# A change to a kernel

A Trainium2 kernel in raw Bass. Each change is traced through the code before it is run; then its result is given, and at the end why.

## The inputs

From the reference program:

~~~python
kernel_name = 'mk_conv_preact_d2_conv_nchw128_1a9ae1'
~~~

The reference program's inputs, by name, type and shape:

~~~text
x: float32 [16, 128, 64, 64]
L0_conv_g_pos: float32 [3, 128, 128, 3, 3]
L0_conv_g_neg: float32 [3, 128, 128, 3, 3]
L0_conv_bias: float32 [128]
L0_conv_input_factor: float32 []
L0_conv_output_factor: float32 []
L1_conv_Wq: float32 [64, 128]
L1_conv_Wk: float32 [64, 128]
L1_conv_Wv: float32 [64, 128]
L1_conv_B: float32 [64, 64]
L1_conv_Wm: float32 [128, 64]
~~~

## The kernel

This version passes the check below. Parts that the changes do not touch are left out, as marked.

~~~python
from contextlib import ExitStack
import concourse.bass as bass
from concourse import mybir
ALU = mybir.AluOpType
ACT = mybir.ActivationFunctionType
F32 = mybir.dt.float32
F16 = mybir.dt.float16
I16 = mybir.dt.int16
P = 128
B, H, W = 16, 64, 64
NP = 3
IC = 64
GROUP = 4
EPS = 1e-5
ROWS = 16
NG = H // ROWS
PX = ROWS * W
HALF = PX // 2
TILES = ROWS // 4
HPX = 2 * PX
HALVES = 2
STEPS = HALVES * NP
SLOTS = 6 * STEPS
RING = 4
# ... lines 25 to 40 stand in the diff
X_MOMENTS = 15
COMBINE = (20, 0)
DOUBLE = (17, 35)
RESIDUAL = (23, 8)
BIAS = (17, 32)
X1_STATS = (26, 31, 8, 9)
X1_SPREAD = 12
X1_GROUP = 15
LOW = (28, 33, 8, 11)
X1_MOMENTS = 15
LEVEL = (17, 19, 20, 24)
QUANTISE = (18, 20, 21, 25)
SQUARE = (19, 21, 24, 26)
CUBIC = (20, 22, 27, 33)
TRANSFORM = (26, 29, 3, 11)
HIGH = (30, 32, 6, 14)
LAST_ORDER = (("keys_values", 0), ("keys_values", 1), ("sums", 0), ("keys_values", 2), ("sums", 1),
              ("keys_values", 3), ("queries", 0), ("sums", 2), ("queries", 1), ("sums", 3), ("queries", 2),
              ("mix", 0), ("queries", 3), ("mix", 1), ("mix", 2), ("mix", 3))
LEVELS = 127.0
C = 0.6 / LEVELS
ALPHA = 0.1 * C * C
WSCALE = 64.0
STEP = 2.0 ** -8
CSCALE = 4.0
PRODUCTS = 6
KAPPA = C * 0.01 / STEP / CSCALE
CLIP = 16.0 / STEP
ROOT = (KAPPA * ALPHA) ** 0.5
def conv_layers_kernel(nc, x, g_pos, g_neg, bias, in_factor, out_factor, Wq, Wk, Wv, Bm, Wm, out):
    x_v = x.rearrange("b c h w -> c b (h w)")
    out_v = out.rearrange("b c h w -> c b (h w)")
    gp_v = g_pos.rearrange("i o c y x -> o i (c y x)")
    gn_v = g_neg.rearrange("i o c y x -> o i (c y x)")
    ctx = ExitStack()
    with ctx:
        def sb(name, shape, dt=F32):
            return ctx.enter_context(nc.sbuf_tensor(name, shape, dt))
        def sem(name):
            return ctx.enter_context(nc.semaphore(name))
        xr = [sb(f"xr{i}", [P, H * W]) for i in range(RING)]
        f = sb("f", [P, H + 2, W])
        T = sb("T", [P, 2, 3, H // 4, 2, W], F16)
        shared = sb("shared", [P, NP * 4 * 3 * P + 4 * 3 * P])
        y2 = [shared[:, k * PX:(k + 1) * PX] for k in range(2)]
        pieces = [shared[:, 4 * PX + k * HALF:4 * PX + (k + 1) * HALF] for k in range(4)]
        t32 = sb("t32", [P, 3, TILES, 2, W])
        WH = sb("WH", [P, NP, 3, PRODUCTS, P], F16)
        WL = sb("WL", [P, NP, 3, PRODUCTS, P], F16)
        q16 = [sb(f"q16{i}", [P, PX], I16) for i in range(2)]
# ... lines 91 to 158 left out
        last_pair = ctx.enter_context(nc.psum_tensor("L", [P, 2, HALF], F32))
        L = [last_pair[:, i, :] for i in range(2)]
# ... lines 161 to 171 left out
        consts_made = sem("consts_made")
# ... lines 173 to 219 left out
        totalled = [sem("totalled0"), sem("totalled1")]
        averaged = [sem("averaged0"), sem("averaged1")]
        spread = [sem("spread0"), sem("spread1")]
        grouped = [sem("grouped0"), sem("grouped1")]
        gstats = [sem("gstats0"), sem("gstats1")]
        gmean = [sem("gmean0"), sem("gmean1")]
        gvar = [sem("gvar0"), sem("gvar1")]
        pool_step = [sem("pool_step0"), sem("pool_step1")]
        scale_made = sem("scale_made")
        scale_ready = sem("scale_ready")
        z_scale = sem("z_scale")
        zf_ready = sem("zf_ready")
        z_made = sem("z_made")
        zl_ready = sem("zl_ready")
        zh_ready = sem("zh_ready")
        last_zf = sem("last_zf")
        last_zl = sem("last_zl")
        kv_ready = sem("kv_ready")
        exp_ready = sem("exp_ready")
        ekv_ready = sem("ekv_ready")
        nd_ready = sem("nd_ready")
        den_log = sem("den_log")
        guess_ready = sem("guess_ready")
        rec_ready = sem("rec_ready")
        refined = sem("refined")
        last_ratio = sem("last_ratio")
        q_ready = sem("q_ready")
        q_copied = sem("q_copied")
        weighted = sem("weighted")
        o_ready = sem("o_ready")
        mix_ready = sem("mix_ready")
        evicted = sem("evicted")
        y_added = [sem("y_added0"), sem("y_added1")]
        second_done = sem("second_done")
        def waits_apart(eng, *waits):
            values = [v if isinstance(v, int) else eng.to_reg(v) for _, v in waits]
            eng.wait_ge(consts_made, 1)
            for (s, _), v in zip(waits, values):
                eng.wait_ge(s, v)
        def turn_pair(n):
            return (A[0], A[1], last_pair)[min(n, 2)]
        def turned(n):
            return turn_pair(n)[:, :, :].rearrange("p a n -> p (a n)")[:, 0:PRODUCTS * P]
        def tap_weights(i):
            return gp[:, i * CK:(i + 1) * CK].rearrange("p (c y x) -> p x y c", y=3, x=3)
        PLACE = ((0, 0), (2, 0), (2, 1), (1, 0), (1, 1), (0, 1))
        block = ctx.enter_context(nc.Block())
        def f_rows(q):
            return f[:, 1 + q * ROWS:1 + (q + 1) * ROWS, :].rearrange("p r w -> p (r w)")
        def integers(q):
# ... lines 270 to 276 stand in the diff
            prev2, prev = images[:2]
            last = B - 1 if isinstance(p, int) and p >= B - 1 else None
            if prev2:
                table = TAIL if last and p - 2 == B - 2 else STEADY
                for k, at in enumerate(table[name]):
                    if at == slot + SLOTS:
                        return p - 2, 2, k
            if prev and (images[2] or not last):
                table = TAIL if last and p - 1 == B - 2 else STEADY
                for k, at in enumerate(table[name]):
                    if at == slot:
                        return p - 1, 3, k
            return None
        def phases(eng, phase):
            phase(0, 0, (False, False, True, True))
            phase(1, 1, (False, True, True, True))
            for p in range(2, 2 + RING):
                phase(p, p % RING, (True, True, True, True))
            with eng.Fori(2 + RING, B - 5, RING) as p:
                for k in range(RING):
                    phase(p + k, (2 + k) % RING, (True, True, True, True))
            phase(B - 2, (B - 2) % RING, (True, True, True, True))
            phase(B - 1, (B - 1) % RING, (True, True, True, False))
            phase(B, B % RING, (True, True, False, False))
        @block.sync
        def _(sp):
            def load(image, m, g):
                cols = slice(g * PX, (g + 1) * PX)
                sp.dma_start(xr[m][:, cols].rearrange("p (a n) -> p a n", a=1),
                             x_v[:, bass.ds(image, 1), cols]).then_inc(loaded[g], 16)
            def store(image, m, k):
                if isinstance(image, int) and image == B - 1:
                    sp.wait_ge(second_done, k + 1)
                else:
                    sp.wait_ge(y_added[k % 2], nth(image, 32, 16 * (k // 2) + 15))
                cols = slice(k * PX, (k + 1) * PX)
                sp.dma_start(out_v[:, bass.ds(image, 1), cols],
                             xr[m][:, cols].rearrange("p (a n) -> p a n", a=1)
                             ).then_inc(stored[k], 16)
            for g in range(NG):
                load(0, 0, g)
            for t, src in ((gp, gp_v), (gn, gn_v)):
                sp.dma_start(t[:, 0:CK], src[:, 0, :]).then_inc(g_loaded[0], 16)
            sp.dma_start(inf[:, :], in_factor.partition_broadcast(P)).then_inc(factors_loaded, 16)
            sp.dma_start(bcol[:, :], bias.rearrange("(c a) -> c a", a=1)).then_inc(factors_loaded, 16)
            sp.dma_start(outf[:, :], out_factor.partition_broadcast(P)).then_inc(factors_loaded, 16)
            for i in range(1, NP):
                sp.dma_start(gp[:, i * CK:(i + 1) * CK], gp_v[:, i, :]).then_inc(g_loaded[i], 16)
                sp.dma_start(gn[:, i * CK:(i + 1) * CK], gn_v[:, i, :]).then_inc(g_loaded[i], 16)
            sp.dma_start(wqk_in[0:IC, :], Wq).then_inc(small_loaded, 16)
# ... lines 327 to 337 left out
            def phase(p, m, images):
# ... lines 339 to 342 left out
                if isinstance(p, int) and p == 0:
                    sp.wait_ge(w_turned, 9)
                    sp.wait_ge(sums_made, NP)
                if isinstance(p, int) and p == 1:
                    sp.wait_ge(w_diff, NP)
                    sp.wait_ge(small_turned, 1)
                if nxt and not (isinstance(p, int) and p + 2 >= B):
# ... lines 350 to 356 left out
                if not cur:
                    for k in range(NG):
                        store(p - 1, (m + 3) % RING, k)
            phases(sp, phase)
            for k in range(NG):
                sp.wait_ge(stored[k], 16 * B)
        @block.tensor
        def _(pe):
            def turn_weights(i, y):
                if y == 0:
                    pe.wait_ge(sums_made, i + 1)
                d = tap_weights(i)
                n = i * 3 + y
                if n >= 3:
                    pe.wait_ge(w_done, n)
                bank = turned(n)
                for j in range(PRODUCTS):
                    src = d[:, 0 if j == 0 else 2, y, :] if j in (0, 5) else U[:, i, j - 1, y, :]
                    last = nc.tensor.matmul(bank[:, j * P:(j + 1) * P], src,
                                            (eye4 if j == 5 else ident)[:, :], start=True, stop=True)
                last.then_inc(w_turned, 1)
            def turn_small():
                pe.wait_ge(small_loaded, 16 * 7)
                pe.wait_ge(w_done, 9)
                nc.tensor.transpose(L[0][:, 0:P], wqk_in, ident[:, :])
                nc.tensor.transpose(L[0][:, P:P + IC], wv_in[0:IC, :], ident[0:IC, 0:IC])
                nc.tensor.transpose(L[1][:, 0:P], bm_in, ident[:, :])
                nc.tensor.transpose(L[1][:, P:2 * P], wm_in, ident[:, :]).then_inc(small_turned, 1)
            def taps(bank, plane, parity, h, j, fresh):
                pair, e = PLACE[j]
                tiles = slice(2 * h * TILES, 2 * (h + 1) * TILES)
                out = bank.rearrange("p (t w) -> p t w", w=W)
                for y, lo, hi in ((1, 0, W), (0, 1, W), (2, 0, W - 1)):
                    wh, wl = WH[:, plane, y, j, :], WL[:, plane, y, j, :]
                    th, tl = (T[:, part, pair, tiles, e, y - 1 + lo:y - 1 + hi] for part in range(2))
                    to = out[:, :, lo:hi]
                    nc.tensor.matmul(to, wh, th, start=fresh and y == 1, stop=False, skip_group_check=True)
                    nc.tensor.matmul(to, wh, tl, start=False, stop=False, skip_group_check=True)
                    done = nc.tensor.matmul(to, wl, th, start=False, stop=y == 2, skip_group_check=True)
                return done
            def others_read(p, slots, images):
                prev2, prev, cur, nxt = images
                for slot in slots:
                    if slot == X_GROUP and nxt:
                        pe.wait_ge(gvar[0], nth(p + 1, 1, 0))
                    if slot == X1_GROUP and prev:
                        pe.wait_ge(gvar[1], nth(p - 1, 1, 0))
                second_read(p, slots, images)
            def second_read(p, slots, images):
                for slot in slots:
# ... lines 407 to 413 stand in the diff
                prev2, prev, cur, nxt = images
                h, i = divmod(n, NP)
                if j == 2:
                    if i == 0:
                        pe.wait_ge(th_ready, nth(p, NP * NG, NP * (2 * h + 2) - 1))
                        pe.wait_ge(tl_ready, nth(p, NG, 2 * h + 1))
                    if not prev and h == 0:
                        pe.wait_ge(w_done, 3 * (i + 1))
                    if prev or n:
                        pe.wait_ge(m2_copied, nth(p, STEPS, n - 1))
                    if n:
                        others_read(p, range(6 * n - 6, 6 * n), images)
                    elif prev:
                        earlier = (not (isinstance(p, int) and p <= 2), prev2, True, True)
                        others_read(p - 1, range(SLOTS - 6, SLOTS), earlier)
                if j == 1 and (prev or n >= 2):
                    pe.wait_ge(rounded, nth(p, STEPS, n - 2))
                bank = (low_pair if j in (2, 4) else A[n % 2])[:, j // 3, :]
                done = taps(bank, i, parity, h, j, True)
                if j == 4:
                    done.then_inc(low_ready, 1)
                if j == 3:
                    done.then_inc(mid_ready, 1)
            def outer(p, parity, n, j):
                h, i = divmod(n, NP)
                if j == 0:
                    pe.wait_ge(mid_mixed, nth(p, STEPS, n))
                done = taps(A[n % 2][:, j // 5, :], i, parity, h, j, False)
                if j == 5:
                    done.then_inc(conv_ready, 1)
            def group_stats(which, image):
                pe.wait_ge(spread[which], nth(image, 1, 0))
                nc.tensor.matmul(low_pair[:, which, 0:GROUP + 1], gsum[:, :], gin[which][:, :],
                                 start=True, stop=True).then_inc(grouped[which], 1)
            def project(bank, cols, w, parts=range(3), crossed=False):
                high, low = (t[:, cols * IC:(cols + 1) * IC] for t in wqkv)
                for m in parts:
                    lhsT, rhs = ((high, zh[w]), (low, zh[w]), (high, zl[w]))[m]
                    for h in range(2):
                        src = rhs[:, h * HALF:(h + 1) * HALF]
                        out = bank[h * IC:(h + 1) * IC, :]
                        if crossed:
                            src = rhs.rearrange("p (r c n) -> p c r n", r=2, n=QUART)[:, h]
                            out = by_half(out)
                        last = nc.tensor.matmul(out, lhsT, src, start=m == 0, stop=m == 2, skip_group_check=True)
                return last
            def keys_values(image, k, w):
                pe.wait_ge(zh_ready, nth(image, NG, k))
                if isinstance(image, int) and image == 0 and k == 0:
# ... lines 463 to 468 stand in the diff
                    pe.wait_ge(last_zl, k // 2 + 1)
                elif isinstance(image, int) and image == B - 1:
                    pe.wait_ge(zl_ready, nth(image, 2 * NG, k))
                else:
                    pe.wait_ge(zl_ready, nth(image, 2 * NG, 2 * k + 1))
                project(banks[w][0], 1, w, (2,))
                project(banks[w][1], 2, w, (2,)).then_inc(kv_ready, 1)
            def numerator_denominator(image, k, w):
                waits_apart(pe, (ekv_ready, nth(image, NG, k)))
                for out, src in zip(sums[w], (ek[w], ekv[w])):
                    for c in range(2):
                        for r in range(2):
                            rows = slice(r * IC, (r + 1) * IC)
                            last = nc.tensor.matmul(out[c * IC:(c + 1) * IC, r, :], eb2[rows, rows],
                                                    src[rows, c * QUART:(c + 1) * QUART], start=True, stop=True)
                last.then_inc(nd_ready, 1)
            def queries():
                project(low_pair[:, 0, :], 0, 0, crossed=True).then_inc(q_ready, 1)
            def last_queries(k):
                pe.wait_ge(last_ratio, k + 1)
                project(banks[k][0], 0, k, crossed=True).then_inc(q_ready, 1)
            def mix(w, out):
                for part in range(2):
                    at = slice(part * QUART, (part + 1) * QUART)
                    for r in range(2):
                        rows = slice(r * IC, (r + 1) * IC)
                        for c in range(2):
                            cols = slice(c * IC, (c + 1) * IC)
                            last = nc.tensor.matmul(out[r][cols, at], wmf[rows, cols], rec[w][rows, at],
                                                    start=True, stop=True)
                last.then_inc(mix_ready, 1)
# ... lines 500 to 506 stand in the diff
                        others_read(p, range(6 * n, slot), images)
                    elif slot == 0:
                        pe.wait_ge(m2_copied, nth(p - 1, STEPS, STEPS - 1))
                        others_read(p - 1, range(SLOTS - 6, SLOTS), (True, True, True, False))
                    else:
                        others_read(p, range(slot), images)
                    if X_GROUP == slot and images[3]:
# ... lines 514 to 527 stand in the diff
                for slot in range(SLOTS):
                    n, place = divmod(slot, 6)
                    if cur and place < 4:
                        middle(p, m % 2, n, (2, 4, 1, 3)[place], images)
                    if place >= 4 and n == 0 and prev and cur:
                        outer(p - 1, 1 - m % 2, STEPS - 1, (0, 5)[place - 4])
                    if slot == 1 and not cur:
                        outer(p - 1, 1 - m % 2, STEPS - 1, 0)
                        outer(p - 1, 1 - m % 2, STEPS - 1, 5)
                    if place >= 4 and n > 0 and cur:
                        outer(p, m % 2, n - 1, (0, 5)[place - 4])
                    if not prev and slot in (2, 3, 4, 8, 9, 10):
                        turn_weights(1 + slot // 6, place - 2)
                    if not prev and slot == 13:
                        turn_small()
                    if slot == X_GROUP and nxt:
                        pe.wait_ge(m2_copied, nth(p, STEPS, n))
                        second_read(p, range(6 * n, slot), images)
                        group_stats(0, p + 1)
                    if slot == X1_GROUP and prev:
                        if cur:
                            pe.wait_ge(m2_copied, nth(p, STEPS, n))
                            second_read(p, range(6 * n, slot), images)
                        else:
                            second_read(p, range(slot), images)
                        group_stats(1, p - 1)
                    second_layer(p, slot, images)
                if not cur:
                    for stage, k in LAST_ORDER:
                        if stage == "keys_values":
                            keys_values(p - 1, k, k)
                        elif stage == "sums":
                            numerator_denominator(p - 1, k, k)
                        elif stage == "queries":
                            last_queries(k)
                        else:
                            pe.wait_ge(o_ready, nth(p - 1, NG, k))
                            mix(k, banks[k])
            pe.wait_ge(consts_made, 1)
            group_stats(0, 0)
            for y in range(3):
                turn_weights(0, y)
            phases(pe, phase)
        @block.scalar
        def _(act):
            def high_weights(i):
                for y in range(3):
                    n = 3 * i + y
                    act.wait_ge(w_turned, n + 1)
                    nc.scalar.copy(WH[:, i, y, :, :].rearrange("p j o -> p (j o)"), turned(n)).then_inc(w_high, 1)
# ... lines 578 to 585 left out
            def level(image, m, q):
# ... lines 587 to 589 left out
                if not (isinstance(image, int) and image == 0 and q < 2):
# ... lines 591 to 593 left out
            def cubic(image, q):
                b = q % 2
                act.wait_ge(quantised, nth(image, NG, q))
                if not (isinstance(image, int) and image == 0):
# ... lines 598 to 600 left out
            def rows_high(image, parity, g):
                act.wait_ge(t_ready, nth(image, NG, g))
                if not (isinstance(image, int) and image == 0):
# ... lines 604 to 626 left out
            def channel_stats(which, src, image, q, before):
                if q == 0:
                    if not (isinstance(image, int) and image == 0):
# ... lines 630 to 659 left out
                nc.scalar.copy(m2[:, :, :], low_pair[:, :, :]).then_inc(m2_copied, 1)
            def adc_round(p, n, first):
                h, i = divmod(n, NP)
                act.wait_ge(conv_ready, nth(p, STEPS, n))
                if not first or h:
                    act.wait_ge(first_done if i else summed, nth(p, HALVES, h - 1))
                nc.scalar.copy(u[i].rearrange("p (t k c) -> p k t c", k=4, c=W)[:, 0:4:3],
                               A[n % 2][:, :, :].rearrange("p e (t w) -> p e t w", w=W)).then_inc(rounded, 1)
            def double(p, h):
                act.wait_ge(rounded, nth(p, STEPS, NP * h))
                act.wait_ge(inner_made, nth(p, STEPS, NP * h))
                nc.scalar.activation(u[0], u[0], ACT.Identity, scale=2.0).then_inc(doubled, 1)
            def add_bias(p, m, h):
                xh = xr[m][:, h * HPX:(h + 1) * HPX]
                nc.scalar.activation(xh, xh, ACT.Identity, bias=bcol[:, :]).then_inc(biased, 1)
            def z_high(image, m, k, w):
                if k == 0:
                    act.wait_ge(z_scale, nth(image, 1, 0))
                nc.scalar.activation(zh[w], xr[m][:, k * PX:(k + 1) * PX], ACT.Identity,
                                     bias=bi2[:, :], scale=rs[1][:, :]).then_inc(zh_ready, 1)
            def z_split(image, m, k):
                if k == 0:
                    act.wait_ge(z_scale, nth(image, 1, 0))
                if k or not (isinstance(image, int) and image == 0):
                    act.wait_ge(zl_ready, nth(image, 2 * NG, 2 * k - 1))
                nc.scalar.activation(z32[:, :], xr[m][:, k * PX:(k + 1) * PX], ACT.Identity,
                                     bias=bi2[:, :], scale=rs[1][:, :]).then_inc(z_made, 1)
                act.wait_ge(z_made, nth(image, NG, k))
                if k or not (isinstance(image, int) and image == 0):
                    act.wait_ge(q_ready, nth(image, NG, k - 1))
                nc.scalar.copy(zh[0], z32[:, :]).then_inc(zh_ready, 1)
            def exponent(image, k, w):
                act.wait_ge(kv_ready, nth(image, NG, k))
                nc.scalar.activation(ek[w], banks[w][0], ACT.Exp, scale=1.0 / WSCALE).then_inc(exp_ready, 1)
            def guess(image, k, w):
                act.wait_ge(nd_ready, nth(image, NG, k))
                nc.scalar.activation(by_half(ek[w]), sums[w][0], ACT.Ln).then_inc(den_log, 1)
                act.wait_ge(den_log, nth(image, NG, k))
                nc.scalar.activation(rec[w], ek[w], ACT.Exp, scale=-1.0).then_inc(guess_ready, 1)
            def copy_queries(image, k):
                act.wait_ge(q_ready, nth(image, NG, k))
                nc.scalar.copy(q32, low_pair[:, 0, :]).then_inc(q_copied, 1)
            def evict(image, k):
                act.wait_ge(mix_ready, nth(image, NG, k))
                if k >= 2 or not (isinstance(image, int) and image == 0):
                    act.wait_ge(y_added[k % 2], nth(image, 32, 16 * (k // 2) - 1))
                nc.scalar.activation(y2[k % 2].rearrange("p (r c n) -> p c r n", r=2, n=QUART),
                                     low_pair[:, :, :].rearrange("p c (r n) -> p c r n", r=2), ACT.Identity,
                                     scale=1.0 / WSCALE).then_inc(evicted, 1)
            def second_layer(p, m, slot, images):
# ... lines 710 to 722 stand in the diff
            def phase(p, m, images):
                prev2, prev, cur, nxt = images
                first = not prev
                before, two_before, after = (m + 3) % RING, (m + 2) % RING, (m + 1) % RING
                for slot in range(SLOTS):
                    n, place = divmod(slot, 6)
                    if first and slot == 0:
                        level(0, 0, 3)
                    if first and slot == 1:
                        cubic(0, 3)
                    if place == 0 and n < 2 and prev and cur:
                        adc_round(p - 1, STEPS - 2 + n, False)
                    if not cur and slot in (0, 2):
                        adc_round(p - 1, STEPS - 2 + slot // 2, False)
                    if place == 0 and n >= 2 and cur:
                        adc_round(p, n - 2, first)
                    if place == 2 and cur:
                        copy_m2(p, n, first)
                    second_layer(p, m, slot, images)
                    if first and slot in (3, 9):
                        high_weights(1 + slot // 9)
                    if first and slot == 14:
                        small_weights()
                    if nxt and slot in X_STATS:
                        q = X_STATS.index(slot)
                        stats_x(p + 1, after, q, (0, p + 1, q - 1) if q else (1, p - 1, 1) if prev else (0, p, 3))
                    if not cur and slot == X1_STATS[2]:
                        last_stats(before)
                    if prev and cur and slot in X1_STATS[2:]:
                        q = X1_STATS.index(slot)
                        stats_x1(p - 1, before, q,
                                 (1, p - 1, 2) if q == 3 else (0, p + 1, 3) if nxt else (1, p - 1, 1))
                    if cur and slot in X1_STATS[:2]:
                        q = X1_STATS.index(slot)
                        stats_x1(p, m, q, (1, p, 0) if q else (1, p - 1, 3) if prev else (0, p + 1, 3))
                    if cur and slot in DOUBLE:
                        double(p, DOUBLE.index(slot))
                    if cur and slot in BIAS:
                        add_bias(p, m, BIAS.index(slot))
                    if cur and slot in HIGH[2:]:
                        rows_high(p, m % 2, HIGH.index(slot))
                    if nxt and slot in LEVEL:
                        level(p + 1, after, LEVEL.index(slot))
                    if nxt and slot in SQUARE:
                        cubic(p + 1, SQUARE.index(slot))
                    if nxt and slot in HIGH[:2]:
                        rows_high(p + 1, 1 - m % 2, HIGH.index(slot))
                if not cur and prev:
                    z_high(p - 1, before, 0, 0)
                    z_high(p - 1, before, 1, 1)
# ... lines 773 to 780 left out
            act.wait_ge(consts_made, 1)
# ... lines 782 to 797 left out
        def _(dve):
# ... lines 799 to 876 left out
            def group_moments(which, image):
# ... lines 878 to 880 left out
                waits_apart(dve, (gstats[which], nth(image, 1, 0)))
# ... lines 882 to 893 left out
            def mixed(p, slot):
# ... lines 895 to 897 left out
                return () if isinstance(p, int) and p == 0 else (p - 1, STEPS - 1)
            def transform(image, g, mixed):
                dve.wait_ge(f_ready, nth(image, NG, min(g + 1, NG - 1)))
                if not (isinstance(image, int) and image == 0 and g == 0):
                    dve.wait_ge(th_ready, nth(image, NP * NG, NP * g - 1))
                    dve.wait_ge(tl_ready, nth(image, NG, g - 1))
                if mixed:
                    dve.wait_ge(mid_mixed, nth(mixed[0], STEPS, mixed[1]))
# ... lines 906 to 933 left out
            def mix_middle(p, n, images):
# ... lines 935 to 945 left out
                elif prev:
# ... lines 947 to 983 left out
                nc.vector.tensor_scalar(u[2], u[2], CLIP, -CLIP, ALU.min, ALU.max).then_inc(clipped_last, 1)
                dve.wait_ge(summed, nth(p, HALVES, h))
                dve.wait_ge(clipped_last, nth(p, HALVES, h))
                nc.vector.tensor_tensor(u[1], u[1], u[2], ALU.add).then_inc(combined, 1)
                dve.wait_ge(combined, nth(p, HALVES, h))
                dve.wait_ge(biased, nth(p, HALVES, h))
                nc.vector.scalar_tensor_tensor(out=xh, in0=u[1], scalar=fin[:, :], in1=xh, op0=ALU.mult, op1=ALU.add
                                               ).then_inc(first_done, 1)
            def last_residual(m):
                p, h = B - 1, 1
                dve.wait_ge(rounded, nth(p, STEPS, NP * h + 2))
                dve.wait_ge(inner_made, nth(p, STEPS, NP * h + 2))
                dve.wait_ge(summed, nth(p, HALVES, h))
                dve.wait_ge(biased, nth(p, HALVES, h))
                for c in range(2):
                    cols = slice(c * PX, (c + 1) * PX)
                    xh = xr[m][:, (2 + c) * PX:(3 + c) * PX]
                    nc.vector.tensor_scalar(u[2][:, cols], u[2][:, cols], CLIP, -CLIP, ALU.min, ALU.max
                                            ).then_inc(clipped_last if c else tail_part, 1)
                    if c:
                        dve.wait_ge(clipped_last, nth(p, HALVES, h))
                    else:
                        dve.wait_ge(tail_part, 1)
                    nc.vector.tensor_tensor(u[1][:, cols], u[1][:, cols], u[2][:, cols], ALU.add
                                            ).then_inc(combined if c else tail_part, 1)
                    if c:
                        dve.wait_ge(combined, nth(p, HALVES, h))
                    else:
                        dve.wait_ge(tail_part, 2)
                    nc.vector.scalar_tensor_tensor(out=xh, in0=u[1][:, cols], scalar=fin[:, :], in1=xh,
                                                   op0=ALU.mult, op1=ALU.add).then_inc(first_done if c else tail_part, 1)
            def last_sums(m):
                count = 1.0 * PX
                dve.wait_ge(first_done, HALVES * B)
                for h in range(2):
                    at = 3 * PX + h * HALF
                    nc.vector.bn_stats(hst[:, h, :], xr[m][:, at:at + HALF]).then_inc(tail_stats, 1)
                dve.wait_ge(tail_stats, 2)
                nc.vector.bn_aggr(hmv[:, :], hst[:, 0:2, :].rearrange("p a b -> p (a b)")).then_inc(tail_stats, 1)
                dve.wait_ge(tail_stats, 3)
                nc.vector.tensor_scalar(hch[:, :], hmv[:, 0:1], shift[1][:, :], None, ALU.add).then_inc(tail_stats, 1)
                dve.wait_ge(tail_stats, 4)
                nc.vector.tensor_scalar(moments[1][:, 0, 3:4], hch[:, :], count, None, ALU.mult).then_inc(tail_moments, 1)
                nc.vector.scalar_tensor_tensor(out=hmv[:, 0:1], in0=hch[:, :], scalar=hch[:, :], in1=hmv[:, 1:2],
                                               op0=ALU.mult, op1=ALU.add).then_inc(tail_stats, 1)
                dve.wait_ge(tail_stats, 5)
                nc.vector.tensor_scalar(moments[1][:, 1, 3:4], hmv[:, 0:1], count, None, ALU.mult).then_inc(tail_moments, 1)
                dve.wait_ge(tail_moments, 2)
            def weighted_values(image, k, w):
                dve.wait_ge(exp_ready, nth(image, NG, k))
                nc.vector.scalar_tensor_tensor(out=ekv[w], in0=banks[w][1], scalar=1.0 / WSCALE, in1=ek[w],
                                               op0=ALU.mult, op1=ALU.mult).then_inc(ekv_ready, 1)
            def ratio(image, k, w):
                dve.wait_ge(q_copied, nth(image, NG, k))
                nc.vector.tensor_tensor(sums[w][1], sums[w][1], by_half(q32), ALU.mult).then_inc(weighted, 1)
                dve.wait_ge(guess_ready, nth(image, NG, k))
                nc.vector.tensor_tensor(sums[w][0], sums[w][0], by_half(rec[w]), ALU.mult).then_inc(rec_ready, 1)
                dve.wait_ge(rec_ready, nth(image, NG, k))
                nc.vector.scalar_tensor_tensor(out=by_half(rec[w]), in0=sums[w][0], scalar=2.0, in1=by_half(rec[w]),
                                               op0=ALU.subtract, op1=ALU.mult).then_inc(refined, 1)
                dve.wait_ge(refined, nth(image, NG, k))
                dve.wait_ge(weighted, nth(image, NG, k))
                nc.vector.scalar_tensor_tensor(out=by_half(rec[w]), in0=sums[w][1], scalar=-1.0 / WSCALE,
                                               in1=by_half(rec[w]), op0=ALU.mult, op1=ALU.mult).then_inc(o_ready, 1)
            def last_ratio_of(k):
                image = B - 1
                dve.wait_ge(guess_ready, nth(image, NG, k))
                nc.vector.tensor_tensor(sums[k][0], sums[k][0], by_half(rec[k]), ALU.mult).then_inc(rec_ready, 1)
                dve.wait_ge(rec_ready, nth(image, NG, k))
                nc.vector.scalar_tensor_tensor(out=by_half(rec[k]), in0=sums[k][0], scalar=2.0, in1=by_half(rec[k]),
                                               op0=ALU.subtract, op1=ALU.mult).then_inc(refined, 1)
                dve.wait_ge(refined, nth(image, NG, k))
                nc.vector.tensor_tensor(by_half(rec[k]), sums[k][1], by_half(rec[k]), ALU.mult).then_inc(last_ratio, 1)
            def last_gate(k):
                dve.wait_ge(q_ready, nth(B - 1, NG, k))
                dve.wait_ge(last_ratio, k + 1)
                nc.vector.scalar_tensor_tensor(out=rec[k], in0=banks[k][0], scalar=-1.0 / WSCALE, in1=rec[k],
                                               op0=ALU.mult, op1=ALU.mult).then_inc(o_ready, 1)
            def second_residual(image, m, k, w):
                dve.wait_ge(mix_ready, nth(image, NG, k))
                for h in range(2):
                    xh = xr[m][:, k * PX:(k + 1) * PX].rearrange("p (r c n) -> p c r n", r=2, n=QUART)[:, h]
                    last = nc.vector.scalar_tensor_tensor(out=xh, in0=by_half(banks[w][h]), scalar=1.0 / WSCALE,
                                                          in1=xh, op0=ALU.mult, op1=ALU.add)
                last.then_inc(second_done, 1)
            def last_z_low(image, m, k):
                z32 = (t32[:, :, :, :, :].rearrange("p j t e w -> p (j t e w)")[:, 0:PX],
                       duo_flat[:, 0:PX])[k // 2]
                dve.wait_ge(z_scale, nth(image, 1, 0))
                nc.vector.tensor_scalar(z32, xr[m][:, k * PX:(k + 1) * PX], rs[1][:, :], bi2[:, :],
                                        ALU.mult, ALU.add).then_inc(last_zf, 1)
                dve.wait_ge(last_zf, k // 2 + 1)
                dve.wait_ge(zh_ready, nth(image, NG, k))
                nc.vector.tensor_tensor(zl[k], z32, zh[k], ALU.subtract).then_inc(last_zl, 1)
            def second_layer(p, m, slot, images):
                at = second("KV_DVE", p, slot, images)
                if at:
                    weighted_values(at[0], at[2], 0)
                at = second("SUMS_DVE", p, slot, images)
                if at:
                    ratio(at[0], at[2], 0)
            def phase(p, m, images):
                prev2, prev, cur, nxt = images
                first = not prev
                before, two_before = (m + 3) % RING, (m + 2) % RING
                for slot in range(SLOTS):
# ... lines 1090 to 1105 left out
                    if cur and slot in TRANSFORM[2:]:
                        g = TRANSFORM.index(slot)
                        transform(p, g, mixed(p, slot))
# ... lines 1109 to 1129 left out
                    if nxt and slot in TRANSFORM[:2]:
                        transform(p + 1, TRANSFORM.index(slot), mixed(p, slot))
# ... lines 1132 to 1170 left out
        def _(pool):
# ... lines 1172 to 1187 left out
            nc.gpsimd.memset(mhalf[:, :], -0.5).then_inc(consts_made, 1)
            pool.wait_ge(consts_made, 1)
# ... lines 1190 to 1194 left out
            def inverse_std(which, image):
                s = pool_step[which]
                waits_apart(pool, (gvar[which], nth(image, 1, 0)))
# ... lines 1198 to 1200 left out
            def scale_x(image):
                inverse_std(0, image)
                pool.wait_ge(pool_step[0], nth(image, 2, 1))
                if not (isinstance(image, int) and image == 0):
# ... lines 1205 to 1208 left out
                waits_apart(pool, (scale_made, nth(image, 1, 0)))
                nc.gpsimd.tensor_scalar(bi1[:, :], gmv[0][:, 0:1], sc1[:, :], -1.0, ALU.mult, ALU.mult
                                        ).then_inc(scale_ready, 1)
            def scale_z(image):
                inverse_std(1, image)
                waits_apart(pool, (pool_step[1], nth(image, 2, 1)))
                nc.gpsimd.tensor_scalar(bi2[:, :], gmv[1][:, 0:1], rs[1][:, :], -1.0, ALU.mult, ALU.mult
                                        ).then_inc(z_scale, 1)
            def z_rest(image, k):
                for h in range(2):
                    cols = slice(h * HALF, (h + 1) * HALF)
                    waits_apart(pool, (zh_ready, nth(image, NG, k)))
                    nc.gpsimd.tensor_tensor(zl[0][:, cols], z32[:, cols], zh[0][:, cols], ALU.subtract
                                            ).then_inc(zl_ready, 1)
            def z_low(image, m, k, w):
                for h in range(2):
                    c = 2 * k + h
                    done = 2 * (k // 2) + h
                    if done == 0:
                        waits_apart(pool, (z_scale, nth(image, 1, 0)))
                    else:
                        waits_apart(pool, (zl_ready, nth(image, 2 * NG, done - 1)))
# ... lines 1231 to 1237 left out
            def rows_low(image, parity, g):
                for pair in range(3):
                    waits_apart(pool, (th_ready, nth(image, NP * NG, NP * g + pair)))
# ... lines 1241 to 1245 left out
            def add_mix(image, m, k):
                waits_apart(pool, (evicted, nth(image, NG, k)))
                nc.gpsimd.dma_start(xr[m][:, k * PX:(k + 1) * PX], y2[k % 2], accum_op=ALU.add
                                    ).then_inc(y_added[k % 2], 16)
            def second_layer(p, m, slot, images):
                at = second("Z_POOL", p, slot, images)
                if at:
                    z_rest(at[0], at[2])
                at = second("ADD_POOL", p, slot, images)
                if at:
                    add_mix(at[0], (m + at[1]) % RING, at[2])
            def phase(p, m, images):
                prev2, prev, cur, nxt = images
                before, two_before = (m + 3) % RING, (m + 2) % RING
                for slot in range(SLOTS):
# ... lines 1261 to 1298 left out
~~~

## The check

Each version is built for the chip and then run in the instruction-level simulator with its race detector on. The run must end, and the outputs must be finite and agree with the reference within bounds. A version can fail by a data race, a semaphore race, a deadlock, NaN or inf, wrong values, a read of memory that it has not written, or a refusal by the build. The simulator fills memory that was never written with NaN and refuses most reads of bytes that still belong to an earlier tile.

## Change 1, to the kernel above

~~~diff
--- before.py
+++ after.py
@@ -25,16 +25,16 @@
 KV_PE = (21, 32, 39, 45)
 SUMS_PE = (22, 33, 40, 46)
 KV_ACT = (21, 32, 39, 44)
-MIX_ACT = (32, 40, 44, 57)
 SUMS_ACT = (23, 34, 41, 45)
+MIX_ACT = SUMS_ACT[1:] + (59,)
 Z_ACT = (18, 25, 35, 41)
 KV_DVE = (22, 33, 40, 46)
 SUMS_DVE = (24, 35, 42, 49)
 Z_POOL = (18, 25, 35, 42)
-ADD_POOL = (35, 42, 49, 59)
-TAIL = {"KV_PE": (20, 26, 32, 36), "SUMS_PE": (22, 28, 34, 38), "MIX_PE": (26, 32, 36, 39),
-        "KV_ACT": (20, 26, 32, 36), "SUMS_ACT": (22, 28, 34, 43), "MIX_ACT": (26, 32, 36, 46), "Z_ACT": (18, 23, 29, 35),
-        "KV_DVE": (21, 27, 33, 36), "SUMS_DVE": (23, 29, 35, 44), "Z_POOL": (18, 23, 29, 35), "ADD_POOL": (27, 33, 37, 48)}
+ADD_POOL = (35, 42, 49, 60)
+TAIL = {"KV_PE": (20, 26, 32, 36), "SUMS_PE": (22, 28, 34, 38), "MIX_PE": (28, 34, 38, 39),
+        "KV_ACT": (20, 26, 32, 36), "SUMS_ACT": (22, 28, 34, 43), "MIX_ACT": (28, 34, 43, 46), "Z_ACT": (18, 23, 29, 35),
+        "KV_DVE": (21, 27, 33, 36), "SUMS_DVE": (23, 29, 35, 44), "Z_POOL": (18, 23, 29, 35), "ADD_POOL": (29, 35, 44, 48)}
 X_STATS = (0, 2, 4, 6)
 X_SPREAD = 9
 X_GROUP = 14
@@ -270,7 +270,7 @@
             return q16[q % 2][:, :].bitcast(F16)
         def nth(image, per_image, m, back=0):
             return image * per_image + (m + 1 - back * per_image)
-        STEADY = {"KV_PE": KV_PE, "SUMS_PE": SUMS_PE, "MIX_PE": KV_PE[1:] + (KV_PE[0] + SLOTS,),
+        STEADY = {"KV_PE": KV_PE, "SUMS_PE": SUMS_PE, "MIX_PE": SUMS_PE[1:] + (SUMS_PE[0] + SLOTS,),
                   "KV_ACT": KV_ACT, "SUMS_ACT": SUMS_ACT, "MIX_ACT": MIX_ACT, "Z_ACT": Z_ACT,
                   "KV_DVE": KV_DVE, "SUMS_DVE": SUMS_DVE, "Z_POOL": Z_POOL, "ADD_POOL": ADD_POOL}
         def second(name, p, slot, images):
@@ -407,7 +407,7 @@
                     at = second("MIX_PE", p, slot, images)
                     if at:
                         pe.wait_ge(evicted, nth(at[0], NG, at[2]))
-                    at = second("SUMS_PE", p, slot, images)
+                    at = second("KV_PE", p, slot, images)
                     if at:
                         pe.wait_ge(q_copied, nth(at[0], NG, at[2]))
             def middle(p, parity, n, j, images):
@@ -463,6 +463,8 @@
                     pe.wait_ge(small_done, 1)
                 if w:
                     pe.wait_ge(rounded, STEPS * B)
+                elif k or not (isinstance(image, int) and image == 0):
+                    pe.wait_ge(o_ready, nth(image, NG, k - 1))
                 project(banks[w][0], 1, w, (0, 1))
                 project(banks[w][1], 2, w, (0, 1))
                 if isinstance(image, int) and image == B - 1 and k % 2 == 0:
@@ -500,7 +502,7 @@
             def second_layer(p, slot, images):
                 n, place = divmod(slot, 6)
                 values, mixed, summed_up = (second(name, p, slot, images) for name in ("KV_PE", "MIX_PE", "SUMS_PE"))
-                if mixed or summed_up:
+                if values or mixed:
                     assert not images[2] or 2 <= place < 5
                     if images[2]:
                         pe.wait_ge(m2_copied, nth(p, STEPS, n))
@@ -514,14 +516,13 @@
                         pe.wait_ge(gvar[0], nth(p + 1, 1, 0))
                     if X1_GROUP == slot and images[1]:
                         pe.wait_ge(gvar[1], nth(p - 1, 1, 0))
+                if values:
+                    keys_values(values[0], values[2], 0)
+                    queries()
                 if mixed:
                     pe.wait_ge(o_ready, nth(mixed[0], NG, mixed[2]))
-                if values:
-                    keys_values(values[0], values[2], 0)
-                if mixed:
                     mix(0, (low_pair[:, 0, :], low_pair[:, 1, :]))
                 if summed_up:
-                    queries()
                     numerator_denominator(summed_up[0], summed_up[2], 0)
             def phase(p, m, images):
                 prev2, prev, cur, nxt = images
@@ -710,13 +711,13 @@
                 at = second("KV_ACT", p, slot, images)
                 if at:
                     exponent(at[0], at[2], 0)
+                    copy_queries(at[0], at[2])
                 at = second("MIX_ACT", p, slot, images)
                 if at:
                     evict(at[0], at[2])
                 at = second("SUMS_ACT", p, slot, images)
                 if at:
                     guess(at[0], at[2], 0)
-                    copy_queries(at[0], at[2])
                 at = second("Z_ACT", p, slot, images)
                 if at:
                     z_split(at[0], (m + at[1]) % RING, at[2])
~~~

### Trace

1. The diff, in order.
 - Tables: `MIX_ACT` becomes (34, 41, 45, 59), the last `ADD_POOL` entry goes 59 to 60, and the TAIL entries for MIX_PE, MIX_ACT and ADD_POOL move later.
 - STEADY `MIX_PE` becomes (33, 40, 46, 58).
 - `second_read` keys its `q_copied` wait on KV_PE.
 - `keys_values` gains an `o_ready` wait for w == 0.
 - The low_pair guard runs for `values or mixed`.
 - `queries()` moves behind `keys_values`, and the mix follows it, before the sums.
 - ACT runs `copy_queries` after `exponent`.
 - Touched: low_pair, banks[0], sums[0], rec[0], q32, zh/zl[0], y2.

2. Slots. STEPS = 6 and SLOTS = 36. For image p-1 in phase p, KV is at 21 and 32, then at 3 and 9 of the next phase. Sums are at 22, 33, 4 and 10. Mixes are at 33, 4, 10 and 22. `assert not images[2] or 2 <= place < 5` sees KV places 3, 2, 3, 3 and mix places 3, 4, 4, 4. In phase 15, image 14 has KV at 20, 26, 32 (place 2) and mixes at 28, 34 (place 4). Image 13 still has KV at 3, 9 and mixes at 4, 10, 22. The assert holds.

3. Can `queries()` overwrite low_pair while another value is live? At slot 21, `m2_copied` for n = 3 is awaited, then `others_read(p, range(18, 21))`. Older readers were awaited by `middle` at slot 18 over slots 12 to 17. At slot 3 the range is 0 to 2, after slot 0 covered 30 to 35 of the phase before. Slots 9 and 32 follow the same pattern. The guard moved with the writer.

4. Can the mix overwrite queries not yet copied? Mix 33 scans 30 to 32 and finds KV 32, so it waits for `q_copied`. Mix 4 finds KV 3, mix 10 finds KV 9, mix 22 finds KV 21. Phase 15 gives mix 22 with KV 20, mix 28 with KV 26, mix 34 with KV 32. Each count is `nth(at[0], NG, at[2])` of the query just made. That closes the overwrite.

5. Where no mix comes first, as in phase 1, the slot 21 copy is still awaited by `middle` at slot 24 through `others_read(range(18, 24))`. Mix evictions are awaited likewise: mix 22 at slot 24, mix 33 at slot 0 of the next phase, mix 4 at slot 6, mix 10 at slot 12. The PSUM page of the Trainium skill makes two engines on one bank and quadrant a collision; here semaphores separate PE from ACT.

6. `keys_values` no longer follows a mix-side `o_ready` wait. Is banks[0] or sums[0] still in use? The new wait is `nth(image, NG, k - 1)` = 4*image + k. Image 0 k 1 waits 1, image 1 k 0 waits 4, image 7 k 2 waits 30, image 14 k 3 waits 59. Image 15 k 0 waits 60. `ratio` increments `o_ready` after waiting on `guess_ready`, `rec_ready`, `refined` and `weighted`, so both sums halves and q32 have been read. Image 0 k 0 keeps `small_done`. The allocation of `banks` and `sums` is left out, but even if they share a bank this wait covers it.

7. Is rec[0] kept until the later mix reads it? KV k+1 runs before mix k. `exponent` k+1 writes ek, not rec. `guess` k+1 writes rec only after `nd_ready` k+1, and the PE issues those matmuls after mix k: slot 33 holds mix 0 then sums 1, and slot 22 holds mix 3 then the next image's sums 0. The skill's TensorE page says MATMULs complete in program order, so the increment covers the mix.

8. q32 is written earlier. `copy_queries` k+1 needs `q_ready` k+1, whose matmuls follow the KV wait for `o_ready` k, and that implies `weighted` k. Its allocation line is left out; no printed line gives it a conflicting alias. ek and ekv have the same ordering through `kv_ready`. zh[0] is rewritten only after `q_ready` k-1, and z_rest rewrites zl[0] after `zh_ready` k, so both remain guarded.

9. Does an engine order close a cycle? ACT slot 8 (`KV_ACT` 44) waits for PE slot 9. PE slot 9 needs `m2_copied` n = 1, and ACT issues `copy_m2` before `second_layer` in slot 8. PE slot 9 also needs `o_ready` k 2, from DVE slot 6. ACT slot 9 evicts k 2 from PE slot 10; that mix needs `q_copied` from ACT slot 8. The outer at slot 10 needs `mid_mixed` n = 0, as the sums at that slot did. ACT slot 23 evicts after PE slot 22, then guesses. No cycle.

10. Tail. In phase 15, KV 26 waits `o_ready` 57 from DVE slot 23, KV 32 waits 58 from DVE 29. In phase 16, slot 0 holds KV 3: it waits the last `m2_copied`, scans 30 to 35 of phase 15 (`q_copied` 2, `evicted` 1) and `o_ready` 59 from DVE 35. Slot 2 scans slots 0 and 1, waits for `q_copied` 3, mixes k 2 and makes sums 3. Slot 3 waits `evicted` k 2 and `o_ready` k 3.

11. Is slot 3 stuck? ACT slot 7 issues `evict` k 2 first, then `guess` k 3; both inputs come from PE slots up to 2. The two `adc_round` calls at ACT slots 0 and 2 need outers already issued by PE slot 1. DVE slot 8 then gives `o_ready` 60. PE continues to mix 3, evicted at ACT slot 10. PE slot 15 scans slots 0 to 14 before group statistics and so covers both evictions. The wait resolves.

12. y2 and y_added. Steady adds are at 35, 6, 13, 24; evictions at 34, 5, 9, 23. In the tail adds at 29, 35, 8, 12 follow evictions at 28, 34, 7, 10. For image 14 k 2, `evict` waits 32*14 + 16 = 464, met by k 0's add. Two adds on one semaphore never overlap, since the second needs an eviction that waits for the first's full count. The DMA page's warning about mixed completions is answered. The store waits for the full 16 too. Some SP lines are left out, but the add moves by one slot only.

13. Weighing: every moved write keeps a guard on printed lines, and no new operand changes engine or memory. The riskiest access is KV k+1 writing banks[0] ahead of mix k, closed by `pe.wait_ge(o_ready, nth(image, NG, k - 1))`. The forecast is a pass, with hidden aliases and hidden waits as the remaining doubt.

Verdict before the run: it passes the check (chance of passing: 85 in 100).

### Result

The version failed with a data race.

~~~text
PsumBankConflict: PSUM bank conflict (core 0): DVE READ(L) and the earlier Activation READ(L) both use PSUM bank 6, partitions 0-31, and nothing orders them: the earlier instruction is Activation instruction #148 and engine DVE is only synchronized with Activation instructions through #142.
Prior Instruction I-7524 : ACT Activation wait:S[nd_ready]>=2 out=[dt.float32@shared_set+4096:[[6144, 128], [1, 512]]] in=[dt.float32@L_set:[[1024, 128], [512, 2], [1, 256]], 0, 1, 0] func=ActivationFunctionType.Ln  update:S[den_log]++1
Current Instruction I-10360 : DVE TensorTensor wait:S[q_copied]>=2 out=[dt.float32@L_set+256:[[1024, 128], [512, 2], [1, 256]]] in=[dt.float32@L_set+256:[[1024, 128], [512, 2], [1, 256]], dt.float32@shared_set+5632:[[6144, 128], [1, 512]]] op=AluOpType.mult  update:S[weighted]++1
~~~

## Trying a fix

The message pairs ACT's `Ln` in `guess`, which waits for `nd_ready` 2, with DVE's first multiply in `ratio`, which waits only for `q_copied` 2. Both use bank 6: `sums[0][0]` starts at L offset 0, `sums[0][1]` at 256, each 256 wide per 512-element bank. Before the change `copy_queries` followed `guess`, so its count implied that `Ln` had read and that the PE sums were there. The change moved `copy_queries(at[0], at[2])` behind `exponent`, so `q_copied` implies neither. Step 6 counted the wait on `guess_ready`, but that wait stands after this multiply. The repair must order the multiply after `Ln` and the sums matmuls; `guess_ready` carries both through ACT's `den_log` and `nd_ready` waits. Moving that wait up keeps the early query copy. `last_ratio_of` already waits this way.

~~~diff
--- before.py
+++ after.py
@@ -1037,6 +1037,6 @@
             def ratio(image, k, w):
                 dve.wait_ge(q_copied, nth(image, NG, k))
+                dve.wait_ge(guess_ready, nth(image, NG, k))
                 nc.vector.tensor_tensor(sums[w][1], sums[w][1], by_half(q32), ALU.mult).then_inc(weighted, 1)
-                dve.wait_ge(guess_ready, nth(image, NG, k))
                 nc.vector.tensor_tensor(sums[w][0], sums[w][0], by_half(rec[w]), ALU.mult).then_inc(rec_ready, 1)
                 dve.wait_ge(rec_ready, nth(image, NG, k))
~~~

`guess_ready` k follows `Ln` and the sums matmuls of k, so every access in `ratio` comes after both. Counts stay the same. `guess` needs nothing from `weighted` k, and DVE already waited for this value one instruction later, so no cycle is added. The remaining risk is a second race or semaphore fault behind this one, in left-out lines or from the moved mixes; the printed waits show none, which favours a pass. Chance of passing: 83 in 100.

The patched version passed the check.

The run confirms that waiting for `guess_ready` before the first multiply of `ratio` clears the race, and no second fault shows; the patched version was not run on a chip. The patch cures the fault and keeps the early query copy. It gives up one overlap: that multiply cannot run beside ACT's second activation in `guess`, the Exp into `rec[w]`. No other printed place needs mending.

## Why change 1 failed

The rule, from the Trainium skill's PSUM page, is that two engines may not be on one PSUM bank and quadrant unordered. Reads against reads count, and different columns do not help. Before the change, ACT's program order, `guess` and then `copy_queries`, protected the multiply.

The PSUM page measured ScalarE-read with VectorE-read raising `PSUM_COLLISION` with wrong data. If the two overlapped on a chip, the same error and wrong data would be expected; this was not run on one.

The trace in hindsight. The forecast was wrong. The gap is the first wait of `ratio`, which no step tested. Step 1 records that ACT "runs `copy_queries` after `exponent`", yet no step asks what else `q_copied` had been signalling.

Step 6 lists the waits that precede `o_ready` and uses them for the end of `ratio`; that conclusion holds, but the step skips the start.

Step 8 follows q32 as a written buffer, and its previous reader through `weighted` k, but does not ask what `ratio` k+1 may start on once the earlier `q_copied` arrives. Step 13 says that "every moved write keeps a guard on printed lines"; the first multiply of `ratio` writes `sums[0][1]`, could now start earlier, and had lost its order after the numerator matmuls and the `Ln`. The step calls KV k+1 writing banks[0] the riskiest access and leaves the doubt to hidden aliases and waits, while the missing order can be read on printed lines; that the two operands share bank 6 is shown only by the message. Step 5 says "here semaphores separate PE from ACT" and applies the bank rule to that pair alone, not to ACT against DVE.

Comparing `guess` with the place that `copy_queries` leaves in the diff would have shown a missing order against the PE's numerator as well as the Ln. The count checks in steps 6, 10 and 12 recount correctly. Step 12's remark that "the add moves by one slot only" is false for the tail, where the first three `ADD_POOL` entries go from 27, 33 and 37 to 29, 35 and 44; the fault did not come from it.

To carry over. When a signalling instruction moves earlier on its engine, list every waiter on its semaphore and check which orderings it gave them only through the instructions it used to follow, including another engine on the same PSUM bank at different columns.
